# A change to a kernel

A Trainium2 kernel in raw Bass. Each change is traced through the code before it is run; then its result is given, and at the end why.

## The inputs

The reference program's inputs, by name, type and shape:

~~~text
L0_attn_hidden_states: float32 [4, 512, 256]
L0_attn_Wq: float32 [256, 256]
L0_attn_bq: float32 [256]
L0_attn_Wk: float32 [256, 64]
L0_attn_bk: float32 [64]
L0_attn_Wv: float32 [256, 64]
L0_attn_bv: float32 [64]
L0_attn_Wo: float32 [256, 256]
L0_attn_bo: float32 [256]
L0_ffn_ln_w: float32 [256]
L0_ffn_ff_ln_w: float32 [256]
L0_ffn_wq: float32 [256, 2048]
L0_ffn_wk: float32 [256, 512]
L0_ffn_wv: float32 [256, 512]
L0_ffn_wo: float32 [2048, 256]
L0_ffn_wg: float32 [256, 16]
L0_ffn_w1: float32 [16, 256, 256]
L0_ffn_w3: float32 [16, 256, 256]
L0_ffn_w2: float32 [16, 256, 256]
L1_attn_q_kernel: float32 [256, 2048]
L1_attn_k_kernel: float32 [256, 512]
L1_attn_v_kernel: float32 [256, 512]
L1_attn_out_kernel: float32 [2048, 256]
L1_ffn_in_gamma: float32 [256]
L1_ffn_in_beta: float32 [256]
L1_ffn_agg_w: float32 [256, 256]
L1_ffn_agg_b: float32 [256]
L1_ffn_pn_gamma: float32 [256]
L1_ffn_pn_beta: float32 [256]
L1_ffn_d1_w: float32 [256, 1024]
L1_ffn_d1_b: float32 [1024]
L1_ffn_d2_w: float32 [1024, 256]
L1_ffn_d2_b: float32 [256]
L1_ffn_bc_w: float32 [256, 256]
L1_ffn_bc_b: float32 [256]
L1_ffn_gate_w: float32 [256, 256]
L1_ffn_gate_b: float32 [256]
L1_ffn_out_gamma: float32 [256]
L1_ffn_out_beta: float32 [256]
~~~

## The kernel

This version passes the check below. Parts that the changes do not touch are left out, as marked.

~~~python
import itertools
import numpy as np
import concourse.bass as bass
from concourse import mybir
from contextlib import ExitStack
P = 128
B, S, D = 4, 512, 256
T = S // P
NT = B * T
KC = D // P
E, TOPK, H = 16, 4, 256
HC = H // P
KV = 4
NEG = -1e30
LN_EPS, RMS_EPS, FFN_EPS = 1e-5, 1e-5, 1e-6
BANK = 512
NU = 4
QW = 512
KW = 128
WQKV = QW + 2 * KW
SH, SKV, SD = 32, 8, 8
KD = SKV * SD
PARTS = 3
# ... lines 24 to 27 left out
GATES, TOKEN = D, D + E
CAP = B * S
SPARE = E * CAP
BLOCKS = B * S * TOPK // P + E - 1
LATER = BLOCKS - E
EW = 3 * KC * H
# ... lines 34 to 37 left out
I32, U32 = mybir.dt.int32, mybir.dt.uint32
ALU, ACT, AX = mybir.AluOpType, mybir.ActivationFunctionType, mybir.AxisListType
class Count:
    def __init__(self, sem):
        self.sem, self.n = sem, 0
    def up(self, by=1):
        self.n += by
        return (self, self.n)
# ... lines 46 to 50 left out
    def wait_ge(self, *values):
        flat, most = list(values), {}
        while flat:
            v = flat.pop()
            if isinstance(v, list):
                flat.extend(v)
            elif v is not None and v[1] > max(self.met.get(v[0], 0), most.get(v[0], 0)):
                most[v[0]] = v[1]
        for count, value in most.items():
            self.eng.wait_ge(count.sem, value)
            self.met[count] = value
class Own:
    def __init__(self, made):
        self.made, self.n = made, 0
    def turn(self):
# ... lines 66 to 71 left out
        self.before, self.full, self.free = (bank.empty, bank.uses - 1), (bank.filled, bank.uses), (bank.empty, bank.uses)
# ... lines 73 to 78 left out
    def take(self):
        self.n += 1
        return Use(self.banks[(self.n - 1) % len(self.banks)])
class Slot:
    def __init__(self, ap, after):
        self.ap, self.after, self.users = ap, after, []
class Ring:
    def __init__(self, aps):
        self.slots, self.n = [Slot(a, []) for a in aps], 0
    def take(self):
        i = self.n % len(self.slots)
        self.slots[i] = Slot(self.slots[i].ap, self.slots[i].users)
        self.n += 1
        return self.slots[i]
class Step:
    def __init__(self, kind, of=None):
        self.kind, self.of = kind, of
# ... lines 96 to 103 left out
class Plan:
    def __init__(self, nc, io, out, ctx):
        self.nc, self.io, self.out, self.ctx = nc, io, out, ctx
        self.order = []
        self.scalar_made, self.vector_made, self.pool_made = (self.count(n) for n in ("scalar_made", "vector_made", "pool_made"))
        banks = [ctx.enter_context(nc.psum_tensor(f"bank{i}", [P, BANK], F32)) for i in range(8)]
        self.banks = [Bank(b[:, :], self.count(f"bank{i}_filled"), self.count(f"bank{i}_empty")) for i, b in enumerate(banks)]
        top = self.allocator(ctx, "g")
        self.res = top("res", [P, NT, D])
        self.ident = top("ident", [P, P])
        self.identb = top("identb", [P, P], BF16)
        self.half = top("minus_half", [P, NT])
# ... lines 116 to 124 stand in the diff
        self.wg = top("wg", [P, KC, E])
        self.sorted_read = self.summed_read = None
        self.parts_saved = nc.dram_tensor("parts_saved", (2, PARTS, D + KD, S), BF16, kind="Internal").ap()
        self.saved = [None] * B
        self.res_ready = [None] * NT
        self.values_weighed = self.count("values_weighed")
    def count(self, name):
        return Count(self.ctx.enter_context(self.nc.semaphore(name)))
# ... lines 133 to 136 left out
    def step(self, kind, of=None):
        s = Step(kind, of)
        self.order.append(s)
        return s
# ... lines 141 to 143 left out
        s.made = [self.pool_made.up() for _ in range(3)]
# ... lines 145 to 153 left out
        s.b, s.count = b, self.count(f"res_loaded{b}")
# ... lines 155 to 157 left out
        s.after = [(b.empty, b.uses) for b in self.banks]
# ... lines 159 to 161 left out
    def fetch(self, pieces):
        s = self.step("fetch")
        i = self.stage.n % 2
        slot = self.stage.take()
        s.pieces = [(view(slot.ap[rows, :]), src) for rows, view, src in pieces]
        s.count, s.after = self.stage_loaded[i], slot.after
        slot.loaded = s.count.up(16 * len(pieces))
        return slot
    def split(self, slot, width, hi, lo, after=None):
        s = self.step("split")
        s.raw, s.hi, s.lo, s.loaded, s.after = slot.ap[:, 0:width], hi, lo, slot.loaded, after
# ... lines 173 to 180 left out
        n.read = []
# ... lines 182 to 184 left out
        s.norm, s.tiles, s.eps, s.ready, s.after = norm, tiles, eps, ready, norm.read
        s.summed = [self.vector_made.up() for _ in tiles]
        s.aggregated = [self.vector_made.up() for _ in tiles]
        s.padded, s.rooted = self.vector_made.up(), self.pool_made.up()
        norm.read = [s.padded]
        return s.rooted
    def feature_major(self, srcs, ready, ring, hi, lo, scale=None, scale_ready=None, after=None):
        made, turned = [], []
# ... lines 193 to 203 left out
    def attention(self, ph, wide, roomy, ahead):
# ... lines 205 to 207 left out
        A = Phase()
        A.wide = wide
        A.hd = hd = 128 if wide else 64
        A.nk = nk = KW // hd
# ... lines 212 to 214 left out
        A.scale = 1.0 / float(np.sqrt(hd))
# ... lines 216 to 219 left out
        def fetch_o(c):
            rows = KV * hd
# ... lines 222 to 229 left out
        A.n_all = sb("n_tiles", [P, 4 * D])
# ... lines 231 to 233 left out
        A.w_hi, A.w_lo = (sb(f"w_{s}", [P, 2, KC * WQKV], F32R) for s in ("hi", "lo"))
        A.o_hi, A.o_lo = (sb(f"o_{s}", [P, 2, KV * D], F32R) for s in ("hi", "lo"))
        A.cs, A.sn = sb("cos", [P, T, hd]), sb("sin", [P, T, hd])
        A.lnw = sb("lnw", [P, KC])
        A.mask = sb("mask", [P, 2 * P], BF16)
# ... lines 239 to 241 left out
        s.after, s.count = fence, self.count(f"p{ph}_const")
        s.cos, s.sin = (io["rope1_cos"], io["rope1_sin"]) if wide else (io["rope0_cos"], io["rope0_sin"])
        s.norm_w = None if wide else io["L0_ffn_ln_w"]
        A.const = s.count.up(32 if wide else 48)
        s.zeroed, s.right, A.masked = (self.pool_made.up() for _ in range(3))
# ... lines 247 to 256 left out
        A.aT_hi, A.aT_lo = (sb(f"aT_{s}", [P, B, KC, S], F32R) for s in ("hi", "lo"))
# ... lines 258 to 266 left out
        small = Ring([sb(f"small{i}", [P, 3, KV])[:, :, :] for i in range(3)])
        norm = self.norm_buffers(sb, "ln")
        A.r2 = sb("rms", [P, T])
        n_tile = Ring([A.n_all[:, i * D:(i + 1) * D] for i in range(4)])
        n_s = 2 if wide else 3
        sring, tring, wring = (Banks(self.banks[i:j]) for i, j in ((0, n_s), (n_s, n_s + 2), (n_s + 2, 8)))
        aT_ready, r2_read = {}, [None]
        def norm_batch(b):
            tiles = [b * T + t for t in range(T)]
            ready = [self.res_ready[i] for i in tiles]
            rooted = self.statistics(norm, [self.res[:, i, :] for i in tiles], LN_EPS, ready)
# ... lines 278 to 296 left out
            made, turned = yield from self.feature_major([x.ap for x in s.slots], s.made, tring, A.aT_hi[:, b], A.aT_lo[:, b],
# ... lines 298 to 385 left out
        def turn(o, kt):
# ... lines 387 to 407 left out
        def project_out(wd):
            o = wd.os[0]
            s = self.step("project_out", A)
            s.o, s.hi, s.lo, s.use = o, wd.hi, wd.lo, wring.take()
            s.ready = [wd.use.free, o_ready[o.c]]
            wd.hi.users.append(s.use.full)
            wd.lo.users.append(s.use.full)
            o_used[o.c] = s.use.full
            s.i = o.b * T + o.t
            s.res_ready = self.res_ready[s.i]
            self.res_ready[s.i] = s.use.free
# ... lines 419 to 425 stand in the diff
                try:
                    return next(routing[0])
                except StopIteration:
                    routing.pop(0)
        routing, done = [], []
        units = [(c, b) for c in range(NU) for b in range(B)]
        normed = {b: norm_batch(b) for b in range(B)}
        made = Phase()
        for n_piece, _ in enumerate(prepare(0, 0, made)):
# ... lines 435 to 438 left out
        for n_u, (c, b) in enumerate(units):
# ... lines 440 to 451 left out
            pieces = 8 * T // (KV * len(steps))
            def beside():
# ... lines 454 to 459 stand in the diff
            if not wide and (c, b) == (NU - 1, 0):
                self.routed = self.router(ph, A.rows, A.n_all, [x.users for x in n_tile.slots] + [self.sorted_clear], self.sorted_clear)
# ... lines 462 to 512 left out
        self.routing = itertools.chain(*routing)
# ... lines 514 to 516 left out
        s.zeroed, A.blanked = self.pool_made.up(), self.vector_made.up()
        s.after = self.tables_made
        A.blank_count = self.count(f"p{ph}_blanked")
    def clear(self, A, e):
        s = self.step("clear", A)
        s.e, s.after = e, self.sorted_read
        self.sorted_clear = A.blank_count.up(16)
    def router(self, ph, rows, b, w_free, sorted_clear):
        R = Phase()
        R.rows = Ring(rows)
        R.hT = Ring([b[:, 0:2 * D]])
        R.lnw, at = b[:, 2 * D:3 * D], 3 * D
        def small(n):
# ... lines 530 to 532 left out
        R.ms, R.rs = small(2), small(2)
        R.ext = small(2 * (E + 4)).rearrange("p (t e) -> p t e", t=2)
        R.rep = small(2 * (E + 4)).rearrange("p (t e) -> p t e", t=2)
        R.top8 = small(16).rearrange("p (t e) -> p t e", t=2)
        R.ex, R.sel, R.pos = (small(2 * E).rearrange("p (t e) -> p t e", t=2) for _ in range(3))
        R.selb = small(E).bitcast(BF16).rearrange("p (t e) -> p t e", t=2)
        R.gs = small(4).rearrange("p (a t) -> p a t", a=2)
        R.place = Ring([small(8).bitcast(U32).rearrange("p (t k) -> p t k", t=2) for _ in range(2)])
        R.most = small(16).rearrange("p (t e) -> p t e", t=2)
        s = self.step("router", R)
        s.count, s.after, s.tables = self.count(f"p{ph}_lnw"), w_free, self.tables_made
        R.lnw_loaded = s.count.up(16)
        R.sentinels = [self.vector_made.up() for _ in range(4)][-1]
        s.padded = [self.vector_made.up() for _ in rows]
        R.started = self.vector_made.up()
        R.clear = sorted_clear
        R.saved = [self.count(f"p{ph}_summed{i}") for i in range(2)]
        R.sent = [self.count(f"p{ph}_sent{i}") for i in range(len(rows))]
        R.free = w_free
        R.n, R.read, R.all_saved, R.all_sent = 0, Phase(), [], []
        R.read.norm = R.read.small = None
        R.counted = R.started
        return R
    def route(self, R, tiles, ring, wait):
# ... lines 557 to 611 stand in the diff
        stack = ExitStack()
        sb = self.allocator(stack, f"p{ph}", ("left", "right")[ph % 2])
        yield
        A = Phase()
        R = self.routed
        fence = self.fence()
        A.w = sb("w", [P, E, EW])
        A.jump = sb("jump", [P, TOPK * TOPK - 1])
        A.upto = sb("upto", [P, E, E])
        A.day = sb("day", [P, 2])
        A.start = sb("start", [P, 2, E])
        A.iota = sb("iota", [P, 2 + 2 * E + TOPK * TOPK - 1], I32)
        h_in = Ring([sb(f"h_in{i}", [P, ROW])[:, :] for i in range(6)])
        hT = Ring([sb(f"hT{i}", [P, D])[:, :] for i in range(2)])
# ... lines 626 to 629 left out
        A.gate = sb("gate", [P, LATER])
        A.pick = sb("pick", [P, E])
        A.over = sb("over", [P, E, TOPK * TOPK - 1])
        A.cnt, A.ov, A.end, A.beg, A.lo, A.inn, A.w1 = (sb(n, [P, E]) for n in ("cnt", "ov", "end", "beg", "lo", "inn", "w1"))
        A.cum = sb("cum", [P, E, E])
        A.three, A.sums, A.list = sb("three", [P, 3, E]), sb("sums", [P, 3]), sb("list", [P, 2])
        A.li = sb("li", [1, 2 * P], I32)
        A.which = sb("which", [P, LATER + 1, E], BF16)
        A.one = sb("one", [P, LATER + 1, E])
        A.xin = sb("xin", [P, NT, D])
        upring, turnring, yring = Banks(self.banks[0:2]), Banks(self.banks[2:6]), Banks(self.banks[6:8])
# ... lines 641 to 647 stand in the diff
        s.iotas = [self.pool_made.up() for _ in range(5)]
        A.tables = [self.vector_made.up() for _ in range(3)]
        def weights(e):
# ... lines 651 to 654 left out
        pieces = self.routing
        for _ in pieces:
            pass
        self.boundary = list(self.boundary) + R.all_sent
# ... lines 659 to 685 left out
        def aturn_block(i):
# ... lines 687 to 689 left out
            o.act.users.append(o.at.full)
        def down_block(i):
            o = block[i]
            s = self.step("block_down", A)
            s.o, o.down, o.y = o, yring.take(), y.take()
# ... lines 695 to 706 stand in the diff
            s.steps = [self.vector_made.up() for _ in range(15)]
            return s.steps
        def spread_list(counted):
            s = self.step("list_spread", A)
            s.counted, s.turned, s.uses = counted, turnring.take(), [turnring.take() for _ in range(2)]
            s.whiched = self.vector_made.up()
            A.rows_listed = A.offsets_listed = s.turned.free
            A.gates_listed = s.uses[1].free
        counted = count_blocks()
# ... lines 716 to 718 left out
        turn_block(1)
        for i in range(BLOCKS):
            if i == 4:
# ... lines 722 to 731 stand in the diff
            if i:
                aturn_block(i - 1)
            up_block(i, 1)
# ... lines 735 to 738 left out
            if i + 2 < BLOCKS:
                turn_block(i + 2)
        aturn_block(BLOCKS - 1)
# ... lines 742 to 750 stand in the diff
    def small_attention(self, ph, ahead):
        io = self.io
        stack = ExitStack()
        sb = self.allocator(stack, f"p{ph}", ("left", "right")[ph % 2])
        A = Phase()
        PRE = "L0_attn_"
        WW = D + 2 * KD + D
        A.w_hi, A.w_lo = (sb(f"w_{s}", [P, KC, WW], F32R) for s in ("hi", "lo"))
        A.bq, A.bk = sb("bq", [P, D // P]), sb("bk", [KD, 1])
        A.bv, A.bo = sb("bv", [P, KD]), sb("bo", [P, D])
        def put(c0, n):
            return lambda a: a[:, 0:KC * WW].rearrange("p (c n) -> p c n", c=KC)[:, :, c0:c0 + n]
        slot = self.fetch([(slice(0, P), put(0, D), chunks(io[PRE + "Wq"])),
# ... lines 764 to 767 left out
        s.after, s.count = self.boundary, self.count(f"p{ph}_const")
# ... lines 769 to 773 left out
        A.q_st = [sb("q_st0", [P, SH, S], BF16)]
        A.k_st = [sb(f"k_st{i}", [P, SKV, S], BF16) for i in range(2)]
        A.fill = sb("fill", [PARTS, 2, S], BF16)
# ... lines 777 to 780 left out
        s.count, s.v_aug = self.count(f"p{ph}_ones"), [x.ap for x in v_aug.slots]
        zeroed, filled, A.ones = [s.zeroed[-1]], s.filled[-1], s.count.up(32)
        s.v_zeroed, s.v_made = [], []
        for _ in range(2):
            s.v_zeroed.append(self.pool_made.up())
            s.v_made.append(self.pool_made.up())
        A.v_filled = s.v_made[-1]
        uT_hi, uT_lo = (Ring([sb(f"uT_{s}{i}", [P, KC, S], F32R)[:, :, :] for i in range(1)]) for s in ("hi", "lo"))
        q32 = Ring([sb(f"q32_{i}", [P, S])[:, :] for i in range(2)])
        A.r32 = sb("r32", [P, S])
# ... lines 791 to 793 left out
        A.nmax = sb("nmax", [P, 2, T, 8])
        A.nm_p = [sb(f"nm_p{i}", [8, PARTS, S], BF16) for i in range(2)]
        A.nm_r = sb("nm_r", [8, S])
# ... lines 797 to 801 left out
        norm = self.norm_buffers(sb, "ln")
        n_tile = Ring([sb(f"n_tile{i}", [P, D])[:, :] for i in range(4)])
        sring, tring = Banks(self.banks[0:3]), Banks(self.banks[3:5])
        oring, wring = Banks(self.banks[5:6]), Banks(self.banks[6:8])
# ... lines 806 to 809 left out
        def prelude(b):
            tiles = [b * T + t for t in range(T)]
            ready = [self.res_ready[i] for i in tiles]
            rooted = self.statistics(norm, [self.res[:, i, :] for i in tiles], LN_EPS, ready)
            yield
            slots, made = [], []
# ... lines 816 to 825 left out
            u_ready, turned = yield from self.feature_major([x.ap for x in slots], made, wring, uh.ap, ul.ap,
# ... lines 827 to 829 left out
            saved = []
# ... lines 831 to 945 left out
        def tail(b):
            oh, ol = oT_hi.take(), oT_lo.take()
            otm = o_tm_of[b]
            o_ready, turned = yield from self.feature_major([otm.ap[:, t, :] for t in range(T)], [o_made[b]] * T, wring,
# ... lines 950 to 960 left out
        for _ in prelude(0):
# ... lines 962 to 965 left out
        for _ in range(LEAD):
# ... lines 967 to 989 left out
        for _ in tail(B - 1):
            pass
        stack.close()
    def thought(self, ph, final, roomy, ahead):
# ... lines 994 to 996 left out
        A = Phase()
        PRE = "L1_ffn_"
        slot = self.fetch([(slice(0, P), lambda a: a[:, 0:KC * D].rearrange("p (c n) -> p c n", c=KC),
# ... lines 1000 to 1003 left out
        A.gw_hi, A.gw_lo = (sb(f"gw_{s}", [P, KC * D], F32R) for s in ("hi", "lo"))
        A.agg, A.bc = sb("agg", [P, KC, D]), sb("bc", [P, KC, D])
        A.d1, A.d2 = sb("d1", [P, KC, HH]), sb("d2", [P, HN, D])
        A.d1b = sb("d1b", [P, HN])
        A.gb, A.og, A.ob = sb("gb", [P, D]), sb("og", [P, D]), sb("ob", [P, D])
# ... lines 1009 to 1012 left out
        first, const = s.first.up(64), s.count.up(16 * 11)
# ... lines 1014 to 1027 left out
        norm_last, norm, nrm4 = (self.norm_buffers(sb, "ll", tiles=B), self.norm_buffers(sb, "ln", tiles=T - 1),
                                 self.norm_buffers(sb, "l4", parts=B, tiles=1))
        norm_out = [self.norm_buffers(sb, f"lo{i}") for i in range(2)]
        wring, cring = Banks(self.banks[0:6]), Banks(self.banks[6:8])
        u_ready, g_ready = {}, {}
        def layer_norm(stats, tiles):
            ready = [self.res_ready[i] for i in tiles]
            rooted = self.statistics(stats, [self.res[:, i, :] for i in tiles], LN_EPS, ready)
# ... lines 1036 to 1073 left out
        def ln4(dst, src, ready, gamma, beta, loaded):
            rooted = self.statistics(nrm4, [src], FFN_EPS, [ready])
# ... lines 1076 to 1081 left out
        read = {"tT": None, "hid": None, "hid2": None}
# ... lines 1083 to 1124 left out
        gated = [self.scalar_made.up() for _ in range(NT)]
# ... lines 1126 to 1186 left out
def tensor_program(pe, plan):
# ... lines 1188 to 1191 left out
    for s in plan.order:
# ... lines 1193 to 1249 left out
        elif s.kind == "weigh":
            first = s.os[0]
# ... lines 1252 to 1421 left out
def scalar_program(act, plan):
    w = Gate(act)
    made = plan.scalar_made.sem
    for s in plan.order:
# ... lines 1426 to 1492 left out
        elif s.kind == "sigmoids":
            for i in range(NT):
                w.wait_ge(s.ready[i])
                act.activation(A.gt[:, i, :], A.gt[:, i, :], ACT.Sigmoid).then_inc(made)
        elif s.kind == "broadcast":
            w.wait_ge(s.use.full)
# ... lines 1499 to 1510 stand in the diff
            w.wait_ge(s.less)
            act.activation(A.ex[:, 0:s.n, :], A.ex[:, 0:s.n, :], ACT.Exp).then_inc(made)
# ... lines 1513 to 1518 left out
        elif s.kind == "block_turn":
            o = s.o
            w.wait_ge(o.turned.full, o.hT.after)
            act.activation(o.hT.ap, o.turned.ap[:, 0:D], ACT.Copy).then_inc(o.turned.free[0].sem)
# ... lines 1523 to 1526 left out
def vector_program(dve, plan):
    w = Gate(dve)
    made = plan.vector_made.sem
    res = plan.res
    for s in plan.order:
# ... lines 1532 to 1697 left out
        elif s.kind == "thought_out":
            n = s.norm
            w.wait_ge(s.rooted, s.halved)
            for t in range(T):
                u = A.u[:, s.b * T + t, :]
                dve.scalar_tensor_tensor(u, u, n.mv[:, t, 0:1], A.og[:, :], ALU.subtract, ALU.mult).then_inc(made)
            for t in range(T):
                i = s.b * T + t
                w.wait_ge(s.scaled[t], s.res_ready[t])
                dve.scalar_tensor_tensor(res[:, i, :], A.u[:, i, :], n.rs[:, t:t + 1], res[:, i, :],
                                         ALU.mult, ALU.add).then_inc(made)
# ... lines 1709 to 1711 left out
        elif s.kind == "blank":
            w.wait_ge(s.zeroed, s.after)
            dve.tensor_copy(A.blank[:, TOKEN:TOKEN + 1].bitcast(I32), plan.token[:, NT:NT + 1]).then_inc(made)
        elif s.kind == "router":
            w.wait_ge(s.after, s.tables)
            for k in range(4):
                dve.memset(A.ext[:, :, E + k], SENT[k]).then_inc(made)
# ... lines 1719 to 1731 stand in the diff
                                         ALU.mult, ALU.mult).then_inc(made)
        elif s.kind == "route_pick":
            n = s.n
# ... lines 1735 to 1740 left out
            dve.tensor_tensor(A.ex[:, 0:n, :], A.ext[:, 0:n, 0:E], A.top8[:, 0:n, 0:1].to_broadcast([P, n, E]),
# ... lines 1742 to 1744 left out
            for t in range(n):
                dve.match_replace(A.rep[:, t, :], A.top8[:, t, :], A.ext[:, t, :], 3.0e38).then_inc(made)
            w.wait_ge(s.replaced[-1])
# ... lines 1748 to 1774 stand in the diff
            dve.tensor_copy(A.day[:, :], A.iota[:, 0:2]).then_inc(made)
            dve.tensor_copy(A.start[:, :, :], A.iota[:, 2:2 + 2 * E].rearrange("p (k e) -> p k e", k=2)).then_inc(made)
            dve.tensor_copy(A.jump[:, :], A.iota[:, 2 + 2 * E:]).then_inc(made)
        elif s.kind == "list_counts":
            done = iter(s.steps)
            def step():
                t = next(done)
                return t
            w.wait_ge(s.counted, s.tables)
            dve.tensor_tensor(A.cnt[:, :], plan.next_row[:, :], plan.first_row[:, :], ALU.subtract).then_inc(made)
            w.wait_ge(step())
            dve.tensor_tensor(A.over[:, :, :], A.cnt[:, :].unsqueeze(2).to_broadcast([P, E, TOPK * TOPK - 1]),
                              A.jump[:, :].unsqueeze(1).to_broadcast([P, E, TOPK * TOPK - 1]), ALU.is_gt).then_inc(made)
            w.wait_ge(step())
            dve.tensor_reduce(A.ov[:, :], A.over[:, :, :], axis=AX.X, op=ALU.add).then_inc(made)
            w.wait_ge(step())
            dve.tensor_tensor(A.cum[:, :, :], A.ov[:, :].unsqueeze(1).to_broadcast([P, E, E]), A.upto[:, :, :], ALU.mult).then_inc(made)
            w.wait_ge(step())
            dve.tensor_reduce(A.end[:, :], A.cum[:, :, :], axis=AX.X, op=ALU.add).then_inc(made)
# ... lines 1794 to 1809 left out
        elif s.kind == "list_spread":
            n = LATER + 1
            w.wait_ge(s.counted[-1])
            dve.tensor_tensor(A.which[:, :, :], plan.ident[:, 0:n].unsqueeze(2).to_broadcast([P, n, E]),
                              A.inn[:, :].unsqueeze(1).to_broadcast([P, n, E]), ALU.mult).then_inc(made)
            w.wait_ge(s.turned.full)
            dve.tensor_copy(A.li[:, :], s.turned.ap[0:1, 0:2 * P]).then_inc(s.turned.free[0].sem)
        elif s.kind == "block_up" and s.half:
            o = s.o
            w.wait_ge(o.silued, o.act.after)
            dve.tensor_tensor(o.act.ap, o.up.ap[:, H:2 * H], o.silu.ap, ALU.mult).then_inc(o.up.free[0].sem)
# ... lines 1821 to 1824 left out
        elif s.kind == "block_down":
            o = s.o
            if o.i < E:
                gate = o.slot.ap[:, GATES + o.i:GATES + o.i + 1]
            else:
                d = o.i - E
                w.wait_ge(o.loaded, o.gated)
                dve.tensor_tensor_reduce(A.pick[:, :], o.slot.ap[:, GATES:GATES + E], A.one[:, d, :], 1.0, 0.0,
# ... lines 1833 to 1841 stand in the diff
def pool_program(pool, plan):
    w = Gate(pool)
    made = plan.pool_made.sem
    own = Own(plan.pool_made)
    for s in plan.order:
# ... lines 1847 to 1849 left out
        elif s.kind == "constants":
            w.wait_ge(own.turn())
            pool.memset(plan.ident[:, :], 0.0).then_inc(made)
            w.wait_ge(own.turn())
            pool.memset(plan.identb[:, :], 0.0).then_inc(made)
            w.wait_ge(*s.zeroed)
            for m in (plan.ident, plan.identb):
                w.wait_ge(own.turn())
# ... lines 1858 to 1895 left out
        elif s.kind == "k_rotate":
# ... lines 1897 to 1900 left out
            to = s.tm.ap[:, QW:QW + nk * P].rearrange("p (g r d) -> p g r d", g=nk, r=nk)
# ... lines 1902 to 1931 left out
        elif s.kind == "thought_constants":
            w.wait_ge(own.turn())
            pool.memset(A.sel[:, :, :], 0.0).then_inc(made)
            w.wait_ge(s.zeroed)
            w.wait_ge(own.turn())
            pool.affine_select(out=A.sel[:, :, :], in_=A.sel[:, :, :], compare_op=ALU.not_equal, fill=1.0, base=0,
                               pattern=[[-1, B], [0, P]], channel_multiplier=1).then_inc(made)
        elif s.kind == "gate_bias":
            w.wait_ge(*s.ready)
            for i in s.tiles:
                w.wait_ge(own.turn())
                pool.tensor_tensor(plan.res[:, i, :], plan.res[:, i, :], A.ob[:, :], ALU.add).then_inc(made)
        elif s.kind == "weight":
            w.wait_ge(*s.ready)
            for i in range(s.b * T, (s.b + 1) * T):
                w.wait_ge(own.turn())
                pool.tensor_tensor(A.gt[:, i, :], A.gt[:, i, :], A.bcast[:, s.b, :], ALU.mult).then_inc(made)
        elif s.kind == "blank":
            w.wait_ge(own.turn())
# ... lines 1951 to 1962 stand in the diff
                                            x.ap, None).then_inc(s.sent[t].sem, 16)
        elif s.kind == "expert_tables":
            w.wait_ge(s.after, own.turn())
            pool.memset(A.upto[:, :, :], 1.0).then_inc(made)
            w.wait_ge(own.turn())
# ... lines 1968 to 1970 left out
            for pattern, base, step in (([[0, 1]], 0, 1), ([[0, 1]], 0, P), ([[CAP, E]], P - SPARE, 0), ([[EW, E]], 0, 0),
                                        ([[P, TOPK * TOPK - 1]], P, 0)):
                w.wait_ge(own.turn())
                pool.iota(A.iota[:, at:at + pattern[0][1]], pattern, base, step).then_inc(made)
# ... lines 1975 to 1982 stand in the diff
    io, res = plan.io, plan.res
    x_tiles = io["L0_attn_hidden_states"].rearrange("b (t p) d -> (b t) p d", p=P)
    for s in plan.order:
        A = s.of
        if s.kind == "load":
            tiles = slice(s.b * T, s.b * T + T)
            sp.dma_start(res[:, tiles, :], x_tiles[tiles].rearrange("t p d -> p t d")).then_inc(s.count.sem, 16)
        elif s.kind == "fetch":
            w.wait_ge(*s.after)
            for dst, src in s.pieces:
                sp.dma_start(dst, src).then_inc(s.count.sem, 16)
        elif s.kind == "attention_constants":
            w.wait_ge(*s.after)
            sp.dma_start(A.cs[:, :, :], s.cos.rearrange("(t p) d -> p t d", p=P)).then_inc(s.count.sem, 16)
            sp.dma_start(A.sn[:, :, :], s.sin.rearrange("(t p) d -> p t d", p=P)).then_inc(s.count.sem, 16)
# ... lines 1998 to 2004 left out
        elif s.kind == "small_constants":
            PRE = "L0_attn_"
# ... lines 2007 to 2023 left out
        elif s.kind == "small_stack":
            qs, ks, saved = A.q_st[s.b % 2], A.k_st[s.b % 2], plan.parts_saved[s.b % 2]
# ... lines 2026 to 2028 left out
            for a in range(PARTS):
                for m in range(PARTS):
                    rows = cols((a * PARTS + m) * SD, SD)
                    sp.dma_start(ks[rows, :, :], saved[m, D:D + KD, :].rearrange("(g d) n -> d g n", d=SD)).then_inc(s.count.sem, 16)
                    sp.dma_start(qs[rows, :, :], saved[a, 0:D, :].rearrange("(h d) n -> d h n", d=SD)).then_inc(s.count.sem, 16)
        elif s.kind == "thought_constants":
            PRE = "L1_ffn_"
# ... lines 2036 to 2047 left out
            for m, k in ((A.gb, "gate_b"), (A.og, "out_gamma"), (A.ob, "out_beta")):
                sp.dma_start(m[:, :], row(k).to_broadcast([P, D])).then_inc(s.count.sem, 16)
            sp.dma_start(A.bc[:, :, :], chunks(io[PRE + "bc_w"])).then_inc(s.count.sem, 16)
        elif s.kind == "thought_last":
            w.wait_ge(s.ready)
            sp.dma_start(A.last[:, :], A.u[P - 1:P, T - 1:NT:T, :]).then_inc(s.count.sem, 16)
        elif s.kind == "thought_out" and s.final:
            tiles = slice(s.b * T, (s.b + 1) * T)
            w.wait_ge(s.made[-1])
            sp.dma_start(plan.out[s.b].rearrange("(t p) d -> p t d", p=P), res[:, tiles, :]).then_inc(s.count.sem, 16)
        elif s.kind == "stored":
            w.wait_ge(s.stored)
        elif s.kind == "constants":
            sp.dma_start(plan.wg[:, :, :], chunks(io["L0_ffn_wg"])).then_inc(s.wg_count.sem, 16)
        elif s.kind == "clear":
            rows = slice(s.e * CAP, (s.e + 1) * CAP) if s.e < E else slice(SPARE, SPARE + P)
            to = plan.sorted[rows, :].rearrange("(j p) n -> p j n", p=P)
            w.wait_ge(A.blanked, s.after)
            sp.dma_start(to, A.blank[:, :].unsqueeze(1).to_broadcast([P, CAP // P if s.e < E else 1, ROW])).then_inc(A.blank_count.sem, 16)
# ... lines 2067 to 2076 stand in the diff
            down = A.w[:, s.e, 2 * KC * H:EW].rearrange("p (c n) -> p c n", c=HC)
            w.wait_ge(s.after)
            sp.dma_start(up[:, 0], chunks(io["L0_ffn_w1"][s.e])).then_inc(s.count.sem, 16)
            sp.dma_start(up[:, 1], chunks(io["L0_ffn_w3"][s.e])).then_inc(s.count.sem, 16)
            sp.dma_start(down, chunks(io["L0_ffn_w2"][s.e])).then_inc(s.count.sem, 16)
        elif s.kind == "block_load":
            o = s.o
            w.wait_ge(s.after, o.slot.after)
            if o.i < E:
                at = o.i * CAP
            else:
                w.wait_ge(s.list)
# ... lines 2089 to 2102 stand in the diff
    plan.whole()
    with nc.Block() as block:
        block.sync(lambda sp: sync_program(sp, plan))
# ... lines 2106 to 2124 left out
def kernel(**inputs):
# ... lines 2126 to 2129 left out
    for name, value in {**inputs, **_rope_tables()}.items():
        a = np.ascontiguousarray(value)
        arrays[f"in_{name}"] = a
        io[name] = nc.dram_tensor(f"in_{name}", a.shape, mybir.dt.from_np(a.dtype), kind="ExternalInput").ap()
# ... lines 2134 to 2137 left out
~~~

## The check

Each version is built for the chip and then run in the instruction-level simulator with its race detector on. The run must end, and the outputs must be finite and agree with the reference within bounds. A version can fail by a data race, a semaphore race, a deadlock, NaN or inf, wrong values, a read of memory that it has not written, or a refusal by the build. The simulator fills memory that was never written with NaN and refuses most reads of bytes that still belong to an earlier tile. The race detector takes semaphore waits and drains, with what follows from them, as order. Queue order serves between TensorE's matmuls and transposes, except in the row-tile case below; on another engine it does not order a compute instruction's write after an earlier compute instruction's read, whatever the distance. It also counts as data races, when nothing orders them, two engines on one PSUM bank and 32-partition quadrant, reads included; two matmuls from different row tiles of one tiling mode into one bank and quadrant; and two Pool instructions in which different Q7 cores both read or both write the same 16 partitions, the cores being counted from each operand's start partition. A wait on an engine's compute instruction covers its earlier compute instructions. Most reads of SBUF or PSUM bytes last written under another tensor's name are refused, padding included.

## Change 1, to the kernel above

~~~diff
--- before.py
+++ after.py
@@ -116,9 +116,10 @@
         mem = [top(f"stage{i}", [P, 1536]) for i in range(2)]
         self.stage = Ring([m[:, :] for m in mem])
         self.stage_loaded = [self.count(f"stage{i}_loaded") for i in range(2)]
-        self.res_saved = nc.dram_tensor("res_saved", (NT, P, D), F32, kind="Internal").ap()
+        self.first_sum = nc.dram_tensor("first_sum", (B * S + P, D), F32, kind="Internal").ap()
+        self.second_sum = nc.dram_tensor("second_sum", (B * S + P, D), F32, kind="Internal").ap()
+        self.res_saved = self.second_sum[0:B * S, :].rearrange("(t p) d -> t p d", p=P)
         self.sorted = nc.dram_tensor("sorted", (SPARE + P, ROW), F32, kind="Internal").ap()
-        self.summed = nc.dram_tensor("summed", (B * S + P, D), F32, kind="Internal").ap()
         self.earlier, self.every = top("earlier", [P, P], BF16), top("every", [P, P], BF16)
         self.first_row, self.next_row = top("first_row", [P, E]), top("next_row", [P, E])
         self.token, self.row_ids = top("token", [P, NT + 1], I32), top("row_ids", [P, E], I32)
@@ -419,7 +420,7 @@
             if not wide and o.c == NU - 1:
                 done.append(s.i)
                 if o.t % 2 or o.b == B - 1 and o.t == 2:
-                    routing.append(self.route(self.routed, list(done), wring, 0 if (o.b, o.t) == (B - 1, T - 1) else 4))
+                    routing.append(self.route(self.routed, list(done), wring, 0 if (o.b, o.t) == (B - 1, T - 1) else 3))
                     done.clear()
         def route_on():
             while routing:
@@ -454,6 +455,7 @@
                 route_on()
                 for _ in range(pieces):
                     next(back, None)
+                route_on()
             if not wide and NU <= n_u < 3 * B:
                 for e in range(2 * (n_u - NU), min(E + 1, 2 * (n_u - NU) + 3) if n_u == 3 * B - 1 else 2 * (n_u - NU) + 2):
                     self.clear(A, e)
@@ -557,55 +559,73 @@
         for _ in range(wait):
             yield
         n = len(tiles)
-        s = self.step("route_norm", R)
-        s.tiles, s.ready, s.after, s.free = tiles, [self.res_ready[i] for i in tiles], R.read.norm, R.free
+        s = self.step("route_square", R)
+        s.tiles, s.ready, s.after = tiles, [self.res_ready[i] for i in tiles], R.read.norm
         s.kept, s.keep_after = R.saved[R.n % 2], self.summed_read
         R.all_saved.append(s.kept.up(16))
-        s.squared = [self.scalar_made.up() for _ in tiles]
-        s.padded, s.rooted = self.vector_made.up(), self.pool_made.up()
-        s.slots = [R.rows.take() for _ in tiles]
-        s.named = [self.vector_made.up() for _ in tiles]
-        s.made = [self.vector_made.up() for _ in tiles]
-        R.read.norm = made = s.made[-1]
-        slots = s.slots
+        s.slots = slots = [R.rows.take() for _ in tiles]
+        s.squared = squared = [self.scalar_made.up() for _ in tiles]
         for i in tiles:
             self.res_ready[i] = [self.res_ready[i], R.all_saved[-1]]
         yield
+        s = self.step("route_mean", R)
+        s.tiles, s.squared, s.slots = tiles, squared, slots
+        s.padded = padded = self.vector_made.up()
+        s.named = [self.vector_made.up() for _ in tiles]
+        yield
+        s = self.step("route_root", R)
+        s.n, s.padded, s.after = n, padded, R.read.norm
+        s.rooted = rooted = self.pool_made.up()
+        yield
+        s = self.step("route_scale", R)
+        s.tiles, s.rooted, s.slots = tiles, rooted, slots
+        R.read.norm = made = [self.vector_made.up() for _ in tiles][-1]
+        yield
         s = self.step("route_turn", R)
-        s.slots, s.ready, s.use, s.hT = slots, made, ring.take(), R.hT.take()
-        turned, hT = s.use.free, s.hT
+        s.slots, s.ready, s.use = slots, made, ring.take()
+        turn = s.use
+        yield
+        s = self.step("route_turned", R)
+        s.n, s.use, s.hT = n, turn, R.hT.take()
+        hT = s.hT
         yield
         s = self.step("route_logits", R)
-        s.n, s.hT, s.ready, s.use = n, hT, turned, ring.take()
+        s.n, s.hT, s.ready, s.use = n, hT, turn.free, ring.take()
         hT.users.append(s.use.full)
         logits = s.use
+        yield
         s = self.step("route_pick", R)
-        s.n, s.use, s.after, s.slots = n, logits, R.read.small, slots
+        s.n, s.use, s.after = n, logits, R.read.small
         s.maxed = [self.vector_made.up() for _ in tiles]
         s.less, s.exped, s.tailed = self.vector_made.up(), self.scalar_made.up(), self.vector_made.up()
         s.replaced = [self.vector_made.up() for _ in tiles]
-        s.selected, s.picked, s.masked, s.total, s.inverted = (self.vector_made.up() for _ in range(5))
-        s.gated = [self.vector_made.up() for _ in tiles]
-        picked, gated = s.picked, s.gated
+        s.selected, s.picked = self.vector_made.up(), self.vector_made.up()
+        picked, exped = s.picked, s.exped
         yield
         s = self.step("route_rank", R)
         s.n, s.ready, s.use = n, picked, ring.take()
         ranks = s.use
+        yield
         s = self.step("route_place", R)
-        s.n, s.use, s.counted, s.slots, s.gated, s.place = n, ranks, R.counted, slots, gated, R.place.take()
-        s.offset, s.chosen = self.vector_made.up(), self.vector_made.up()
+        s.n, s.use, s.counted, s.slots, s.exped, s.place = n, ranks, R.counted, slots, exped, R.place.take()
+        place = s.place
+        s.offset, s.masked, s.chosen, s.total = (self.vector_made.up() for _ in range(4))
         s.most = [self.vector_made.up() for _ in tiles]
-        s.placed = self.vector_made.up()
+        s.inverted, s.placed = self.vector_made.up(), self.vector_made.up()
+        s.gated = [self.vector_made.up() for _ in tiles]
         R.counted, R.read.small = s.use.free, [s.placed, s.use.free]
-        s.clear = R.clear
+        ready = [s.placed, s.gated]
+        yield
+        s = self.step("route_send", R)
+        s.slots, s.place, s.ready, s.clear = slots, place, ready, R.clear
         s.sent = []
         for x in slots:
-            k = (R.rows.n - n + len(s.sent)) % len(R.sent)
+            k = R.rows.slots.index(x)
             s.sent.append(R.sent[k])
-            x.sent = R.sent[k].up(16 * TOPK)
-            x.users.append(x.sent)
-            s.place.users.append(x.sent)
-            R.all_sent.append(x.sent)
+            sent = R.sent[k].up(16 * TOPK)
+            x.users.append(sent)
+            place.users.append(sent)
+            R.all_sent.append(sent)
         R.n += 1
     def experts(self, ph, ahead):
         io = self.io
@@ -641,7 +661,6 @@
         A.w_count = [self.count(f"p{ph}_w{e}") for e in range(E)]
         w_ready = [c.up(48) for c in A.w_count]
         h_loaded = [self.count(f"p{ph}_h{i}") for i in range(6)]
-        A.x_count = self.count(f"p{ph}_x")
         s = self.step("expert_tables", A)
         s.after = fence
         s.upto = [self.pool_made.up() for _ in range(2)]
@@ -695,12 +714,11 @@
             o.aT.users.append(o.down.full)
             o.gated = A.gates_listed if i >= E else None
             o.picked = self.vector_made.up() if i >= E else None
-            s.count, s.before = A.add_count[i % 2], A.added
-            s.first = R.all_saved
-            A.added = s.count.up(16)
-            o.y.users.append(A.added)
-            o.slot.users.append(A.added)
-        A.add_count, A.added = [self.count(f"p{ph}_add{i}") for i in range(2)], None
+            s.count, s.before = A.add_count[i % 2], A.added[i % 2]
+            A.added[i % 2] = s.count.up(16)
+            o.y.users.append(A.added[i % 2])
+            o.slot.users.append(A.added[i % 2])
+        A.add_count, A.added = [self.count(f"p{ph}_add{i}") for i in range(2)], [R.all_saved, self.saved]
         def count_blocks():
             s = self.step("list_counts", A)
             s.R, s.counted, s.tables = R, R.counted, A.tables
@@ -722,10 +740,6 @@
                 spread_list(counted)
             if i + 4 < E:
                 weights(i + 4)
-            if i == E:
-                s = self.step("expert_x", A)
-                s.saved, s.count = list(self.saved), A.x_count
-                A.x_loaded = s.count.up(16)
             if i == BLOCKS - 8:
                 ahead()
             up_block(i, 0)
@@ -742,9 +756,9 @@
         down_block(BLOCKS - 1)
         for b in range(B):
             s = self.step("expert_sum", A)
-            s.b, s.count, s.added = b, self.count(f"p{ph}_sum{b}"), A.added
+            s.b, s.count, s.added = b, self.count(f"p{ph}_sum{b}"), list(A.added)
             s.res_ready = [self.res_ready[b * T + t] for t in range(T)]
-            s.loaded = self.summed_read = s.count.up(16)
+            s.loaded = self.summed_read = s.count.up(32)
             for t in range(T):
                 self.res_ready[b * T + t] = self.vector_made.up()
         stack.close()
@@ -1499,12 +1513,12 @@
             act.activation(A.bcast[:, s.b, :], s.use.ap[:, 0:D], ACT.Copy).then_inc(s.use.free[0].sem)
         elif s.kind == "router":
             w.wait_ge(s.after)
-        elif s.kind == "route_norm":
+        elif s.kind == "route_square":
             for t, i in enumerate(s.tiles):
                 w.wait_ge(s.ready[t], s.after, s.slots[t].after)
                 act.activation(s.slots[t].ap[:, 0:D], plan.res[:, i, :], ACT.Square, accum_out=A.ms[:, t:t + 1]).then_inc(made)
-        elif s.kind == "route_turn":
-            n = len(s.slots) * D
+        elif s.kind == "route_turned":
+            n = s.n * D
             w.wait_ge(s.use.full, s.hT.after)
             act.activation(s.hT.ap[:, 0:n], s.use.ap[:, 0:n], ACT.Copy).then_inc(s.use.free[0].sem)
         elif s.kind == "route_pick":
@@ -1719,13 +1733,14 @@
             for x in A.rows.slots:
                 dve.memset(x.ap[:, TOKEN + 1:ROW], 0.0).then_inc(made)
             dve.tensor_copy(plan.next_row[:, :], plan.first_row[:, :]).then_inc(made)
-        elif s.kind == "route_norm":
+        elif s.kind == "route_mean":
             n = len(s.tiles)
             w.wait_ge(s.squared[-1])
             dve.tensor_scalar(A.ms[:, 0:n], A.ms[:, 0:n], 1.0 / D, RMS_EPS, ALU.mult, ALU.add).then_inc(made)
             for t, i in enumerate(s.tiles):
                 w.wait_ge(s.slots[t].after)
                 dve.tensor_copy(s.slots[t].ap[:, TOKEN:TOKEN + 1].bitcast(I32), plan.token[:, i:i + 1]).then_inc(made)
+        elif s.kind == "route_scale":
             for t, i in enumerate(s.tiles):
                 w.wait_ge(s.rooted, A.lnw_loaded)
                 dve.scalar_tensor_tensor(s.slots[t].ap[:, 0:D], plan.res[:, i, :], A.rs[:, t:t + 1], A.lnw,
@@ -1748,27 +1763,27 @@
             dve.tensor_tensor(A.sel[:, 0:n, :], A.rep[:, 0:n, 0:E], A.ext[:, 0:n, 0:E], ALU.not_equal).then_inc(made)
             w.wait_ge(s.selected)
             dve.tensor_copy(A.selb[:, 0:n, :], A.sel[:, 0:n, :]).then_inc(made)
-            w.wait_ge(s.exped)
-            dve.tensor_tensor(A.ex[:, 0:n, :], A.ex[:, 0:n, :], A.sel[:, 0:n, :], ALU.mult).then_inc(made)
-            w.wait_ge(s.masked)
-            dve.tensor_reduce(A.gs[:, 0, 0:n], A.ex[:, 0:n, :], axis=AX.X, op=ALU.add).then_inc(made)
-            w.wait_ge(s.total)
-            dve.reciprocal(A.gs[:, 1, 0:n], A.gs[:, 0, 0:n]).then_inc(made)
-            w.wait_ge(s.inverted)
-            for t in range(n):
-                dve.tensor_scalar(s.slots[t].ap[:, GATES:GATES + E], A.ex[:, t, :], A.gs[:, 1, t:t + 1], None, ALU.mult).then_inc(made)
         elif s.kind == "route_place":
             n = s.n
             w.wait_ge(s.use.full, s.counted, s.place.after)
             dve.tensor_tensor(A.pos[:, 0:n, :], s.use.ap[:, 0:n * E].rearrange("p (t e) -> p t e", t=n),
                               plan.next_row[:, :].unsqueeze(1).to_broadcast([P, n, E]), ALU.add).then_inc(made)
+            w.wait_ge(s.exped)
+            dve.tensor_tensor(A.ex[:, 0:n, :], A.ex[:, 0:n, :], A.sel[:, 0:n, :], ALU.mult).then_inc(made)
             w.wait_ge(s.offset)
             dve.tensor_tensor(A.pos[:, 0:n, :], A.pos[:, 0:n, :], A.sel[:, 0:n, :], ALU.mult).then_inc(made)
+            w.wait_ge(s.masked)
+            dve.tensor_reduce(A.gs[:, 0, 0:n], A.ex[:, 0:n, :], axis=AX.X, op=ALU.add).then_inc(made)
             w.wait_ge(s.chosen)
             for t in range(n):
                 dve.max(A.most[:, t, :], A.pos[:, t, :]).then_inc(made)
+            w.wait_ge(s.total)
+            dve.reciprocal(A.gs[:, 1, 0:n], A.gs[:, 0, 0:n]).then_inc(made)
             w.wait_ge(s.most[-1])
             dve.tensor_scalar(s.place.ap[:, 0:n, :], A.most[:, 0:n, 0:TOPK], -1.0, None, ALU.add).then_inc(made)
+            w.wait_ge(s.inverted)
+            for t in range(n):
+                dve.tensor_scalar(s.slots[t].ap[:, GATES:GATES + E], A.ex[:, t, :], A.gs[:, 1, t:t + 1], None, ALU.mult).then_inc(made)
             dve.tensor_tensor(plan.next_row[:, :], plan.next_row[:, :], s.use.ap[:, 2 * E:3 * E], ALU.add).then_inc(s.use.free[0].sem)
         elif s.kind == "expert_tables":
             w.wait_ge(s.iotas[-1])
@@ -1833,9 +1848,12 @@
                                          ALU.mult, ALU.add, A.gate[:, d:d + 1]).then_inc(made)
                 gate = A.gate[:, d:d + 1]
             w.wait_ge(o.down.full, o.loaded, o.picked, o.y.after)
-            dve.tensor_scalar(o.y.ap, o.down.ap[:, 0:D], gate, None, ALU.mult).then_inc(o.down.free[0].sem)
+            if o.i % 2:
+                dve.tensor_scalar(o.y.ap, o.down.ap[:, 0:D], gate, 0.5, ALU.mult, ALU.mult).then_inc(o.down.free[0].sem)
+            else:
+                dve.tensor_scalar(o.y.ap, o.down.ap[:, 0:D], gate, None, ALU.mult).then_inc(o.down.free[0].sem)
         elif s.kind == "expert_sum":
-            w.wait_ge(s.loaded, A.x_loaded)
+            w.wait_ge(s.loaded)
             for t in range(T):
                 i = s.b * T + t
                 dve.scalar_tensor_tensor(res[:, i, :], res[:, i, :], 0.5, A.xin[:, i, :], ALU.mult, ALU.add).then_inc(made)
@@ -1951,12 +1969,12 @@
             pool.memset(A.blank[:, :], 0.0).then_inc(made)
         elif s.kind == "router":
             w.wait_ge(s.after)
-        elif s.kind == "route_norm":
-            n = len(s.tiles)
+        elif s.kind == "route_root":
+            n = s.n
             w.wait_ge(s.padded, s.after, own.turn())
             pool.tensor_tensor(A.rs[:, 0:n], A.ms[:, 0:n], plan.half[:, 0:n], ALU.pow).then_inc(made)
-        elif s.kind == "route_place":
-            w.wait_ge(s.clear, s.placed, *s.gated)
+        elif s.kind == "route_send":
+            w.wait_ge(s.clear, *s.ready)
             for t, x in enumerate(s.slots):
                 for k in range(TOPK):
                     pool.indirect_dma_start(plan.sorted[:, :], bass.IndirectOffsetOnAxis(s.place.ap[:, t, k:k + 1], 0),
@@ -1975,8 +1993,9 @@
                 at += pattern[0][1]
         elif s.kind == "block_down":
             o = s.o
-            w.wait_ge(o.down.free, s.before, s.first)
-            pool.indirect_dma_start(plan.summed[:, :], bass.IndirectOffsetOnAxis(o.slot.ap[:, TOKEN:TOKEN + 1].bitcast(U32), 0),
+            w.wait_ge(o.down.free, s.before)
+            to = plan.second_sum if o.i % 2 else plan.first_sum
+            pool.indirect_dma_start(to[:, :], bass.IndirectOffsetOnAxis(o.slot.ap[:, TOKEN:TOKEN + 1].bitcast(U32), 0),
                                     o.y.ap, None, compute_op=ALU.add).then_inc(s.count.sem, 16)
 def sync_program(sp, plan):
     w = Gate(sp)
@@ -2067,10 +2086,10 @@
         elif s.kind == "router":
             w.wait_ge(s.after)
             sp.dma_start(A.lnw, io["L0_ffn_ff_ln_w"].rearrange("(a n) -> a n", a=1).to_broadcast([P, D])).then_inc(s.count.sem, 16)
-        elif s.kind == "route_norm":
+        elif s.kind == "route_square":
             t0, n = s.tiles[0], len(s.tiles)
             w.wait_ge(*s.ready, s.keep_after)
-            sp.dma_start(plan.summed[t0 * P:(t0 + n) * P, :].rearrange("(t p) d -> p t d", p=P),
+            sp.dma_start(plan.first_sum[t0 * P:(t0 + n) * P, :].rearrange("(t p) d -> p t d", p=P),
                          res[:, t0:t0 + n, :]).then_inc(s.kept.sem, 16)
         elif s.kind == "expert_weights":
             up = A.w[:, s.e, 0:2 * KC * H].rearrange("p (c i n) -> p i c n", c=KC, i=2)
@@ -2089,14 +2108,12 @@
                 d = o.i - E
                 at = sp.value_load(A.li[0:1, d:d + 1], min_val=0, max_val=SPARE)
             sp.dma_start(o.slot.ap, plan.sorted[bass.ds(at, P), :]).then_inc(s.count.sem, 16)
-        elif s.kind == "expert_x":
-            w.wait_ge(*s.saved)
-            sp.dma_start(A.xin[:, :, :], plan.res_saved.rearrange("t p d -> p t d")).then_inc(s.count.sem, 16)
         elif s.kind == "expert_sum":
             tiles = slice(s.b * T, (s.b + 1) * T)
-            w.wait_ge(s.added, *s.res_ready)
-            sp.dma_start(res[:, tiles, :], plan.summed[s.b * T * P:(s.b + 1) * T * P, :].rearrange("(t p) d -> p t d", p=P)
+            w.wait_ge(*s.added, *s.res_ready)
+            sp.dma_start(res[:, tiles, :], plan.first_sum[s.b * T * P:(s.b + 1) * T * P, :].rearrange("(t p) d -> p t d", p=P)
                          ).then_inc(s.count.sem, 16)
+            sp.dma_start(A.xin[:, tiles, :], plan.res_saved[tiles].rearrange("t p d -> p t d")).then_inc(s.count.sem, 16)
 def build(nc, io, out):
     ctx = ExitStack()
     plan = Plan(nc, io, out, ctx)
~~~

### Trace

1. Hunks in order.
   - Plan: `summed` goes. `first_sum` and `second_sum` come, each (2176, 256) F32 in DRAM. `res_saved` becomes a view of rows 0..2047 of `second_sum`.
   - Attention: the routing delay drops from 4 to 3, and a second `route_on()` is added.
   - `route`: five steps become eleven, and gate arithmetic moves from `route_pick` to `route_place`.
   - Experts: `A.x_count` and step `expert_x` go. `A.added` becomes a pair, one entry per block parity.
   - `expert_sum`: the count rises by 32 and both chains are waited for.
   - Scalar, Vector, Pool and Sync programs: branches are renamed to match. Odd blocks get a factor 0.5, scatters choose a table by parity, and xin is loaded per batch.

2. Arithmetic. Before: `res = 0.5*summed + xin`, with summed = h + all blocks and xin = x. Now `first_sum` = h + even blocks, and `second_sum` = x + 0.5*odd blocks. The result 0.5*first + second = x + 0.5*(h + even + odd) is equal. `dve.tensor_scalar(..., gate, 0.5, ALU.mult, ALU.mult)` has a [P,1] pointer scalar and an immediate, PSUM source, fp32 SBUF output: legal.

3. Vector counts in the new route. Plan order in `route_place` is offset, masked, chosen, total, most (n), inverted, placed, gated (n). The program issues pos add, ex*sel, pos*sel, reduce, max (n), reciprocal, place, gates (n). They agree for n = 2 and n = 1. `route_pick` keeps maxed, less, tailed, replaced, selected, picked, with `exped` on ScalarE. `route_mean` issues padded then named; `route_scale` issues n. These agree too.

4. Can the next route overwrite `ex`, `sel` or `gs` early? `R.read.small = [s.placed, s.use.free]`, and `use.free` is incremented by the `next_row` add, the last Vector instruction of the step, after the gate writes. A wait on it covers the earlier ones, so this closes. For `rs`, `route_root` takes `R.read.norm` before `route_scale` replaces it, so it holds the previous route's last scale: right.

5. `k = R.rows.slots.index(x)`: could `x` have left the ring before `route_send`? `route_on` drains `routing[0]` to its end before the next generator, and the takes sit inside the generator. So no other route takes a row in between, and the slot is still listed. Pool's `w.wait_ge(s.clear, *s.ready)` gets a tuple and a list, and `Gate.wait_ge` flattens lists. Slot data is complete: gates by `s.gated`, the scaled row and token by earlier Vector instructions that this wait covers.

6. Scatter chains. BLOCKS = 2048*4/128 + 15 = 79, so 40 even and 39 odd; the final values are 640 and 624. Block 0 has before = `R.all_saved`. Block 1 has before = `self.saved`. Block 2 waits count0 >= 16, block 3 waits count1 >= 16, block 78 waits count0 >= 624. Each accumulate waits for the earlier one on its own table, as the Trainium skill's DMA page demands. The two tables are distinct tensors, so even and odd need no mutual order.

7. The loads. `s.count.up(32)` meets two 16-increment DMAs on a per-batch semaphore, and Vector waits for the full 32. `w.wait_ge(*s.added, *s.res_ready)` names both final values. `A.xin[:, tiles, :]` for b = 0..3 covers tiles 0..15, all that Vector reads. That place is in order.

8. What exactly is held in `s.before` of block 1? The new line is `[R.all_saved, self.saved]`, and then `s.count, s.before = A.add_count[i % 2], A.added[i % 2]`. The step holds the list object `self.saved`, not a copy. The removed line was `s.saved, s.count = list(self.saved), A.x_count`, which froze the values at plan time. When is the list read? `build` calls `plan.whole()` first and only then hands the programs to the block. Pool evaluates `w.wait_ge(o.down.free, s.before)` after every phase has been planned. It therefore sees the final contents of `self.saved`.

9. Do the contents change after the first experts phase? `self.saved = [None] * B` is built once, to be filled per batch, and the filling line is left out. Evidence that phases, the non-wide attention and experts among them, run more than once:
   - `self.sorted_read = self.summed_read = None` at start, with `summed_read` assigned in `expert_sum`, whose only shown use is `s.keep_after` of a later route.
   - `clear` waits on `self.sorted_read` of an earlier round.
   - `thought(self, ph, final, ...)` stores the output only where `s.final`.
   
   One round would make the first two of these idle. In the second round the save of x fills the same four entries with new values.

10. The consequence, with two rounds. Block 1 of round 1 on Pool waits for the round-2 saves of res, if the entries are assigned in place. Those need `res_ready` of round 2, which needs round 1's `expert_sum` on Vector. That waits `s.loaded`, and its Sync DMA waits count1 >= 624. Count1 gets its first 16 only from block 1's scatter. Pool stops at block 1, count1 stays 0, Sync stops at `expert_sum`, and Vector stops too: a cycle. Whether the later value is on the same Count or a new one makes no difference; it cannot be reached first.

11. Is `R.all_saved` aliased in the same harmful way? It belongs to one router's Phase, and every route of that round is planned by `for _ in pieces: pass` before the blocks. Its final contents are this round's saves, so it closes. In the last round `self.saved` also has the right values.

12. Reuse of `second_sum` across rounds. A batch's new save, if it waits on `res_ready`, follows Vector's `expert_sum` and hence the loads and both chains. The save's own waits are left out. The spare rows 2048..2175 are accumulated onto without a shown initial write, as `summed` was; no reader takes them, since both loads stop at row 2048.

13. Weighing. Arithmetic, counts, ring slots and parity chains hold. The fault met first is block 1's wait in round 1, which reads a list mutated by later planning; the removed `list(...)` was the guard. It rests on left-out lines assigning `self.saved[b]` in place and on a second round, both strongly indicated. The forecast is a deadlock, with Pool waiting on a save that comes after its own scatter.

Verdict before the run: it deadlocks (chance of passing: 27 in 100).

### Result

The version deadlocked.

~~~text
DeadlockException: Deadlock detected!
simulate(): machine quiescent with 6 timeline(s) still parked — deadlock:
  Core 0: PL waits for SP, SP waits for PL.
  Core 0: PL is stuck at I-3332 (EventSemaphore, just before kernel.py:1998): p3_saved3 (Sem180) is 0 and must be >= 16. SP I-1344 (DMACopy, kernel.py:2023) would add 16, but comes 493 instructions after I-182, where SP is stuck.
  Core 0: SP is stuck at I-182 (DMACopy, kernel.py:2110): p1_add1 (Sem162) is 0 and must be >= 16. PL I-3336 (DMACopy, kernel.py:1998) would add 16, but comes 3 instructions after I-3332, where PL is stuck; 38 more instructions would add to it.
  Core 0: ACT is stuck at I-22278 (Activation, kernel.py:1536): bank5_filled (Sem113) is 140 and must be >= 141. PE I-35550 (Matmult, kernel.py:1408) would add 1, but comes 2 instructions after I-35548, where PE is stuck; 349 more instructions would add to it.
  Core 0: PE is stuck at I-35548 (EventSemaphore, just before kernel.py:1408): p1_h1 (Sem156) is 16 and must be >= 32. SP I-182 (DMACopy, kernel.py:2110) would add 16, but SP is stuck at it; 11 more instructions would add to it.
  Core 0: DVE is stuck at I-9789 (EventSemaphore, just before kernel.py:1854): p1_add1 (Sem162) is 0 and must be >= 16. PL I-3336 (DMACopy, kernel.py:1998) would add 16, but comes 3 instructions after I-3332, where PL is stuck; 38 more instructions would add to it.
~~~

## Trying a fix

Step 8 found it, with steps 9 and 10: block 1's `s.before` is the live list `self.saved`, so Pool at line 1998 waits for `p3_saved3`, a save of a later phase, while Sync at line 2110 waits for `p1_add1`. A repair freezes the values at plan time; `list(self.saved)` does.

~~~diff
--- before.py
+++ after.py
@@ -719,5 +719,5 @@
             o.y.users.append(A.added[i % 2])
             o.slot.users.append(A.added[i % 2])
-        A.add_count, A.added = [self.count(f"p{ph}_add{i}") for i in range(2)], [R.all_saved, self.saved]
+        A.add_count, A.added = [self.count(f"p{ph}_add{i}") for i in range(2)], [R.all_saved, list(self.saved)]
         def count_blocks():
             s = self.step("list_counts", A)
~~~

The copy is taken while the experts phase is planned, as in the removed `list(self.saved)`, so block 1 waits for saves of its own round, which precede the blocks. `R.all_saved` belongs to one router and is complete by then. The remaining risk lies in a second fault: a later phase's saves of x now overwrite the table that `expert_sum` reads, and their waits are left out; likely they follow `res_ready`. The copy also must come after all saves are planned. Chance of passing: 80 in 100.

The patched version passed the check.

The run confirms that the frozen list removes the deadlock and that no second fault appears in the check; the patched version was not run on a chip. The patch cures the fault and gives up nothing of the change. The forecast's doubt over the saves that overwrite the table rested on left-out lines; the passed check shows no race there.

## Why change 1 failed

The rule is the code's own: `build` finishes `plan.whole()` before any program is emitted, so a list that a step holds by reference is read with the contents that later planning left in it. The pair `(count, value)` is fixed when it is made; the list around it is not. Before the change, `list(self.saved)` in `expert_x` took that copy during planning.

The emitted queues contain the cycle, so a chip would hang too (not run); the Trainium skill's page on debugging hangs lists unsatisfiable semaphore waits as a cause.

The trace in hindsight. The trace reached the real cause; step 8 decided it. Step 1 is false: "five steps become eleven"; the old route has six (norm, turn, logits, pick, rank, place). Step 10 is false: "Sync stops at `expert_sum`"; SP stops at I-182, block 7's load into `h_in1`, held by `o.slot.users.append(A.added[i % 2])`. DVE likewise stops at a `block_down` wait for `p1_add1`, not at `expert_sum`. The cycle therefore closes earlier, through slot reuse and SP queue order.

Step 6's 40, 39, 640 and 624 recount correctly. Steps 9 and 10 rested on left-out lines for the in-place assignment, which the result settles. A second run of the experts stays unshown; a save in phase 3 is enough. The trace named no second fault, and the patched version showed none.

To carry over. When a plan is built in full before programs are emitted, and a change drops a `list(...)` copy or stores a shared list in a step, check whether later planning assigns into that list and which phase's values the wait will then hold.
